# A change to a kernel

A Trainium2 kernel in raw Bass. Each change is traced through the code before it is run; then its result is given, and at the end why.

## The inputs

The reference program's inputs, by name, type and shape:

~~~text
x: float32 [8, 512, 256]
ctx_768: float32 [8, 64, 192]
L0_xattn_ln1_w: float32 [256]
L0_xattn_ln1_b: float32 [256]
L0_xattn_ln2_w: float32 [192]
L0_xattn_ln2_b: float32 [192]
L0_xattn_ln3_w: float32 [256]
L0_xattn_ln3_b: float32 [256]
L0_xattn_Wq: float32 [256, 256]
L0_xattn_Wkv: float32 [192, 512]
L0_xattn_Wproj: float32 [256, 256]
L0_xattn_bproj: float32 [256]
L0_xattn_W1: float32 [256, 1024]
L0_xattn_b1: float32 [1024]
L0_xattn_W2: float32 [1024, 256]
L0_xattn_b2: float32 [256]
L1_xattn_Wq1: float32 [256, 1024]
L1_xattn_Wk1: float32 [256, 1024]
L1_xattn_Wv1: float32 [256, 1024]
L1_xattn_Wo1: float32 [1024, 256]
L1_xattn_bo1: float32 [256]
L1_xattn_Wq2: float32 [256, 1024]
L1_xattn_Wk2: float32 [192, 1024]
L1_xattn_Wv2: float32 [192, 1024]
L1_xattn_Wo2: float32 [1024, 256]
L1_xattn_bo2: float32 [256]
L1_xattn_Wp: float32 [256, 2048]
L1_xattn_bp: float32 [2048]
L1_xattn_Wf: float32 [1024, 256]
L1_xattn_bf: float32 [256]
L1_xattn_g1: float32 [256]
L1_xattn_b1: float32 [256]
L1_xattn_g2: float32 [256]
L1_xattn_b2: float32 [256]
L1_xattn_g3: float32 [256]
L1_xattn_b3: float32 [256]
~~~

## The kernel

This version passes the check below. Parts that the changes do not touch are left out, as marked.

~~~python
import numpy as np
import concourse.bass as bass
from concourse import mybir
from concourse.alu_op_type import AluOpType as ALU
from contextlib import ExitStack
FP = mybir.dt.float32
FR = mybir.dt.float32r
ACT = mybir.ActivationFunctionType
AX = mybir.AxisListType
NB, NT, C, CC, NK, FF = 8, 512, 256, 192, 64, 1024
EPS = 1e-5
P_LN1W, P_LN1B, P_LN2W, P_LN2B, P_LN3W, P_LN3B = 0, 2, 4, 6, 8, 10
P_G1, P_B1, P_G2, P_B2, P_G3, P_B3 = 12, 14, 16, 18, 20, 22
P_FB1, P_FBP, NPAR = 24, 32, 48
K_ID, K_M1, K_M2, K_M3, K_S1, K_S3, K_S4, NCON = 0, 128, 640, 1152, 1280, 1792, 1920, 2176
# ... lines 16 to 27 left out
class Line:
    def __init__(self, eng, sem):
        self.eng, self.sem, self.count, self.items, self.seen = eng, sem, 0, [], {}
    def wait(self, *marks):
        for m in marks:
            if m is None:
                continue
            sem, n = m
            if self.seen.get(sem.name, 0) >= n:
                continue
            self.seen[sem.name] = n
            self.items.append((0, self.eng.wait_ge, (sem, n), {}))
    def quiet(self, f, *a, **k):
        self.items.append((0, f, a, k))
    def do(self, f, *a, **k):
        self.items.append((1, f, a, k))
        self.count += 1
        return (self.sem, self.count)
    def last(self):
        return (self.sem, self.count)
# ... lines 48 to 55 left out
    def start(self, line, out, in_):
        line.items.append((16, line.eng.dma_start, (out, in_), {}))
        line.items[-1] = (0, start_dma, (line.eng, out, in_, self.sem), {})
        self.count += 16
        return (self.sem, self.count)
def start_dma(eng, out, in_, sem):
    eng.dma_start(out, in_).then_inc(sem, 16)
def build(nc, x, ctx_in, par, con, bias, wts, out):
    es = ExitStack()
    with es:
        R = es.enter_context(nc.sbuf_tensor("R", [128, NR], FR))
        F = es.enter_context(nc.sbuf_tensor("F", [128, NF], FP))
        PS = es.enter_context(nc.psum_tensor("PS", [128, 4096], FP))
        xs = nc.dram_tensor("xs", [NB, NT, C], FP, kind="Internal").ap()
        sd = nc.dram_tensor("sd", [4, 4096], FP, kind="Internal").ap()
# ... lines 71 to 73 left out
        act = Line(nc.scalar, sem("act_done"))
        dve = Line(nc.vector, sem("dve_done"))
        pool = Line(nc.gpsimd, sem("pool_done"))
        sp = Line(nc.sync, sem("sp_done"))
# ... lines 78 to 81 left out
        pt_c = Port(sem("const_in"))
        pt_b = Port(sem("bias_in"))
        pt_1 = [Port(sem(f"sum_in{i}")) for i in range(2)]
        pt_2 = [Port(sem(f"rec_out{i}")) for i in range(2)]
        pt_3 = [Port(sem(f"rec_in{i}")) for i in range(2)]
# ... lines 87 to 98 left out
            def take(self, *dims):
                off = self.at
                self.at += int(np.prod(dims))
                assert self.at <= self.size, (self.at, self.size)
                return shaped(self.a, off, dims)
        ra, fa = Area(R, NR), Area(F, NF)
        def pair(*dims):
            return ra.take(*dims), ra.take(*dims)
        def f32(ap):
            return ap.bitcast(FP)
        def bank(i, n=1):
            return PS[:, 512 * i:512 * (i + n)]
        free = [[] for _ in range(8)]
        def barrier():
            marks = [ln.last() for ln in (pe, act, dve, pool)] + [(p.sem, p.count) for p in ports if p.count]
            for ln in lines:
                ln.wait(*marks)
# ... lines 116 to 118 left out
        def one(o, l, r, start, stop, mark=False, share=False):
            f = pe.do if mark else pe.quiet
            return f(mm, o, l, r, start=start, stop=stop, skip_group_check=share)
        def mm3(o, L, Rr, start, stop, mark=False, share=False):
            one(o, L[0], Rr[0], start, False, share=share)
            one(o, L[0], Rr[1], False, False, share=share)
            return one(o, L[1], Rr[0], False, stop, mark, share=share)
        def rnd(line, o, i):
            if line is act:
                return act.do(nc.scalar.activation, o, i, ACT.Identity)
            if line is dve:
                return dve.do(nc.vector.tensor_copy, o, i)
            return pool.do(nc.gpsimd.tensor_scalar, o, i, 1.0, 1.0, ALU.mult, ALU.mult)
        def rest(line, o, i, hi):
            return line.do(line.eng.tensor_tensor, o, i, f32(hi), ALU.subtract)
        ident = fa.take(128)
        prm = fa.take(NPAR)
        ve = fa.take(4)
        rstd = fa.take(4)
        mhalf = fa.take(4)
        stt = fa.take(4, 6)
        mv = fa.take(4, 2)
# ... lines 141 to 147 stand in the diff
        c_in = pt_c.start(sp, ident, con[:, K_ID:K_ID + 128])
        c_in = pt_c.start(sp, prm, par)
        k_mh = pool.do(nc.gpsimd.memset, mhalf, -0.5)
        def view(t, b):
            return t[b].rearrange("(p q) c -> p q c", p=128)
        x_ready = {}
        x_free = [None] * 3
        sto = [None] * 3
        def load_x(b, src):
            sp.wait(x_free[b % len(X)], sto[b % len(X)])
            x_ready[b] = pt_x[b % len(X)].start(sp, X[b % len(X)], view(src, b))
# ... lines 159 to 165 stand in the diff
                m = dve.do(nc.vector.bn_stats, stt[:, q, :], src[:, q, 0:n])
            dve.wait(m)
            for q in range(4):
                m = dve.do(nc.vector.bn_aggr, mv[:, q, :], stt[:, q, :])
            dve.wait(m)
            m = dve.do(nc.vector.tensor_scalar, ve, mv[:, :, 1], EPS, None, ALU.add)
            pool.wait(m, k_mh)
            m = pool.do(nc.gpsimd.tensor_tensor, rstd, ve, mhalf, ALU.pow)
            dve.wait(m)
            for q in range(4):
                m = dve.do(nc.vector.tensor_scalar, xt[:, q, 0:n], src[:, q, 0:n], mv[:, q, 0:1],
                           rstd[:, q:q + 1], ALU.subtract, ALU.mult)
            return m
        def ln_a(b):
            ln["a"] = stats(X[b % len(X)], C, x_ready[b])
            pool.wait(ln["a"], b_in[0])
            x_ready[b] = pool.do(nc.gpsimd.tensor_tensor, X[b % len(X)], X[b % len(X)],
                                 brow.unsqueeze(1).to_broadcast([128, 4, C]), ALU.add)
        def ln_b(b0, wcol, bcol, ready):
            for k in range(2):
                pe.wait(ready, *free[b0 + k])
                for q in range(4):
# ... lines 188 to 204 stand in the diff
        def weights(names, stage):
            n_st = stage.shape[1] // 512
            used = [None] * n_st
            jobs = []
            for key, hi, lo in names:
                src = wts[key]
                rows, cols = src.shape
                for k in range((rows + 127) // 128):
                    n = min(128, rows - 128 * k)
                    for c0 in range(0, cols, 512):
                        w = min(512, cols - c0)
                        jobs.append((key, hi[0:n, k, c0:c0 + w], lo[0:n, k, c0:c0 + w],
                                     src[128 * k:128 * k + n, c0:c0 + w], n, w))
            done = {}
            for i, (key, hi, lo, src, n, w) in enumerate(jobs):
# ... lines 220 to 222 left out
                m = pt_w[s].start(sp, st, src)
                dve.wait(m)
                h = rnd(dve, hi, st)
                eng = pool if i % 3 == 0 else dve
                eng.wait(h)
                used[s] = rest(eng, lo, st, hi)
                done.setdefault(key, {})[eng is pool] = used[s]
# ... lines 230 to 272 stand in the diff
            sel = ra.take(4, 128)
            yd = pair(2, NB, 2, NK)
            yn = pair(2, NT)
            X.append(fa.take(4, C))
            m1f = fa.take(8, 64)
# ... lines 278 to 285 stand in the diff
            SR = [fa.take(32) for _ in range(2)]
            M = fa.take(4, 128)
            OF, SF, RS = fa.take(NT), fa.take(NT), fa.take(NT)
            q_s = [pair(NT) for _ in range(3)]
            k_s = [pair(512) for _ in range(3)]
            v_s = [pair(4, 128) for _ in range(3)]
            nm_s = ra.take(NT)
            P = pair(4, NT)
            o_s = [pair(NT) for _ in range(4)]
            take_bias(0)
            pt_c.start(sp, m1f, con[:, K_M1:K_M1 + 512].rearrange("p (a b) -> p a b", a=8))
            pt_c.start(sp, m2s, con[:, K_M2:K_M2 + 512].rearrange("p (a b) -> p a b", a=4))
            m = pt_c.start(sp, self_, con[:, K_S1:K_S1 + 512].rearrange("p (a b) -> p a b", a=4))
            cx = X[1][:, :, 0:CC]
            cin = pt_x[1].start(sp, cx, ctx_in.rearrange("b s c -> (b s) c").rearrange("(q p) c -> p q c", p=128))
            load_x(0, x)
            w = weights([("kv", *Wk), ("q", *Wq), ("proj", *Wp)], stage)
            dve.wait(m)
            rnd(dve, m2, m2s)
            c_ready = rnd(dve, sel, self_)
            z = dve.do(nc.vector.memset, M, 0.0)
            a = stats(cx, CC, cin)
            for k, n in ((0, 128), (1, 64)):
                pe.wait(a)
                for q in range(4):
# ... lines 311 to 317 stand in the diff
                h = rnd(dve, yn[0][0:n, k, :], xf[0:n, k, :])
                dve.wait(h)
                l = rest(dve, yn[1][0:n, k, :], xf[0:n, k, :], yn[0][0:n, k, :])
                dve.wait(l)
                for part in range(2):
# ... lines 323 to 330 stand in the diff
                    m = mm3(bank(2 + g), [v[0:n, k, 128 * g:128 * g + 128] for v in Wk],
                            [v[0:n, k, :] for v in yn], k == 0, k == 1, mark=(k == 1))
                act.wait(m)
                h = rnd(act, KT[0][:, g, :], bank(2 + g))
                dve.wait(h)
                kt_ready = rest(dve, KT[1][:, g, :], bank(2 + g), KT[0][:, g, :])
            ln_a(0)
            ln_b(6, P_LN1W, P_LN1B, ln["a"])
            n_ready = {0: ln_c()}
            for i in range(6):
                free[i] = [act.last()]
            NU = 2 * NB
            q_rdy, k_rdy, v_rdy, nm_rdy, o_rdy = {}, {}, {}, {}, {}
            s1_done, c_done, d_done = {}, {}, {}
            ex = {"n": 0, "st": [None, None]}
            p_rdy, p_free, pw = {}, {}, {}
            nmr = {"red": None}
            norm = {"of": None, "rs": None, "sq": None}
            vf = {"free": None}
            def A(w_):
                b, g = divmod(w_, 2)
                s = w_ % 3
                pe.wait(n_ready[b], *w["q"], *free[6])
# ... lines 354 to 358 left out
                act.wait(m, c_done.get(w_ - 3))
# ... lines 360 to 363 left out
                pool.wait(kt_ready, c_ready, c_done.get(w_ - 3))
# ... lines 365 to 368 left out
            def V(u):
                b, g = divmod(u, 2)
                s = u % 3
                if g == 0:
                    pe.wait(*w["kv"], *free[7])
                    for k, n in ((0, 128), (1, 64)):
                        m = mm3(bank(7)[:, 0:256], [v[0:n, k, b, :, :].rearrange("p a b -> p (a b)") for v in yd],
                                [v[0:n, k, 256:512] for v in Wk], k == 0, k == 1, mark=(k == 1))
                    act.wait(m, vf["free"])
                    h = rnd(act, VF[0], bank(7)[:, 0:256])
                    dve.wait(h)
                    vf["rdy"] = rest(dve, VF[1], bank(7)[:, 0:256], VF[0])
                    free[7] = [vf["rdy"]]
                pool.wait(vf["rdy"], d_done.get(u - 3))
                for part in range(2):
                    v_rdy[u] = vf["free"] = pool.do(
                        nc.gpsimd.tensor_tensor, v_s[s][part],
                        f32(VF[part])[:, 128 * g:128 * g + 128].unsqueeze(1).to_broadcast([128, 4, 128]),
                        m2f, ALU.mult)
            def B(u, q):
                s = u % 3
                bk = 6 + q % 2
                pe.wait(q_rdy[u], k_rdy[u], *free[bk])
                m = one(bank(bk), q_s[s][0][:, 128 * q:128 * q + 128], k_s[s][0], True, True, mark=True)
                dve.wait(m, nmr["red"], z)
                r = dve.do(nc.vector.tensor_reduce, M[:, q, 0:8], bank(bk).rearrange("p (a b) -> p a b", a=8),
                           AX.X, ALU.max)
                free[bk] = [r]
                nmr[q] = r
            def NM(u, bk=6):
                pe.wait(nmr[3], *free[bk])
                for q in range(4):
                    f = pe.do if q == 3 else pe.quiet
                    m = f(nc.tensor.transpose, bank(bk)[:, 128 * q:128 * q + 128], M[:, q, :], ident)
                nmr["red"] = m
                act.wait(m, c_done.get(u - 1))
                nm_rdy[u] = act.do(nc.scalar.activation, nm_s, bank(bk), ACT.Identity, scale=-1.0)
                free[bk] = [nm_rdy[u]]
            def Cc(t, j):
                s = t % 3
                bk = 2 * j
                pe.wait(q_rdy[t], k_rdy[t], *free[bk])
# ... lines 411 to 413 left out
                pe.wait(nm_rdy[t])
# ... lines 415 to 423 left out
            def Pj(t, j, n, e):
                pv = [v[:, 2 * j:2 * j + 2, :].rearrange("p a b -> p (a b)") for v in P]
                pool.wait(e, p_free.get(j))
# ... lines 427 to 431 left out
            def D(d, j):
                s = d % 3
                pe.wait(p_rdy[d, j], v_rdy[d])
# ... lines 435 to 443 left out
                if j == 1:
                    act.wait(m, norm["of"], norm["sq"])
                    e1 = act.do(nc.scalar.activation, SF, bank(5), ACT.Identity)
                    e2 = act.do(nc.scalar.activation, OF, bank(4), ACT.Identity)
# ... lines 448 to 450 left out
                    sp.wait(norm["rs"], e1)
                    m1 = pt_1[i].start(sp, SQ[i], SF[0:128:16, :])
                    norm["sq"] = m1
                    norm["m1", d] = m1
            def N1(d):
                i = d % 2
                dve.wait(norm["m1", d], norm.get(("sr", i)))
# ... lines 458 to 463 left out
                for h in range(8):
                    m3 = pt_3[i].start(sp, RS[16 * h:16 * h + 16, :],
                                       dr[512 * h:512 * h + 512].partition_broadcast(16))
                norm["m3", d] = m3
            def N2(d):
                s = d % 4
                dve.wait(norm["m3", d], norm["e2"], norm.get(("on", 0)))
                m = dve.do(nc.vector.tensor_tensor, OF, OF, RS, ALU.mult)
                norm["rs"] = m
                pool.wait(m, norm.get(("e", d - 4)))
                h = rnd(pool, o_s[s][0], OF)
                pool.wait(h)
                o_rdy[d] = rest(pool, o_s[s][1], OF, o_s[s][0])
                norm["of"] = o_rdy[d]
            for s in range(-2, NU + 3):
                t, u, w_, d = s, s + 1, s + 2, s - 1
                ok = lambda v: 0 <= v < NU
# ... lines 481 to 498 left out
                if ok(t):
                    e1 = Cc(t, 1)
# ... lines 501 to 518 left out
        def mlp(gated, bi, wcol, bcol, names, src, dst):
# ... lines 520 to 530 left out
            n_ready = {0: ln_c()}
            N = 8 * NB
            h_rdy, o_done, hfree, gfree = {}, {}, {}, {}
            per = 2 if gated else 1
            nb = {"n": 0}
            def up(n):
                b, m_ = divmod(n, 8)
                pe.wait(n_ready[b], *w[names[0]])
# ... lines 539 to 551 left out
                if gated:
                    act.wait(m, gfree.get(n - 3))
                    g = act.do(nc.scalar.activation, gf[s], bank(bks[1]), ACT.Gelu,
                               bias=prm[:, P_FBP + 8 + m_:P_FBP + 9 + m_])
                    dve.wait(g, hfree.get(n - 3))
# ... lines 557 to 560 left out
                else:
                    act.wait(m, hfree.get(n - 3))
# ... lines 563 to 565 left out
                pool.wait(h, o_done.get(n - 4))
# ... lines 567 to 569 left out
            def down(n):
# ... lines 571 to 575 left out
                for q in range(4):
                    o = bank(o0 + q // 2)[:, 256 * (q % 2):256 * (q % 2) + 256]
                    lhs = [v[:, 128 * q:128 * q + 128] for v in hs[n % 4]]
                    m = mm3(o, lhs, [v[:, m_, :] for v in W2], m_ == 0 and q % 2 == 0, m_ == 7,
                            mark=(q == 3), share=True)
                o_done[n] = m
                if m_ == 7:
                    dve.wait(m, x_ready[b])
                    for i in range(2):
                        xv = X[b % len(X)][:, 2 * i:2 * i + 2, :]
                        r = dve.do(nc.vector.tensor_tensor, xv,
                                   bank(o0 + i).rearrange("p (a c) -> p a c", a=2), xv, ALU.add)
                        free[o0 + i] = [r]
                    x_free[b % len(X)] = r
                    store_x(b, dst, r)
            for n in range(N + 2):
                if n < N:
                    up(n)
                    b, m_ = divmod(n, 8)
                    if b + 1 < NB:
                        if m_ == 2:
                            load_x(b + 1, src)
                        if m_ == 5:
                            ln_a(b + 1)
                        if m_ == 7:
                            k = nb["n"] % 4
                            b0 = k if k < 3 else 0
                            ln_b(b0, wcol, bcol, ln["a"])
                            n_ready[b + 1] = ln_c()
                if n >= 2:
                    down(n - 2)
# ... lines 607 to 617 stand in the diff
            pst = [wk[:, 1024 * i:1024 * i + 1024] for i in range(2)]
            OA, OB = wk[:, 2048:2560], wk[:, 2560:3072]
# ... lines 620 to 634 stand in the diff
            ln_b(6, P_G1, P_B1, ln["a"])
# ... lines 636 to 655 stand in the diff
                s = g % 2
                c0 = 128 * p
                pe.wait(n_ready[b], *w["v1"], *free[bk])
                for i in range(2):
                    kt = 2 * half + i
                    o = bank(bk)[:, 256 * i:256 * i + 256]
# ... lines 662 to 696 stand in the diff
                for q in range(4):
# ... lines 698 to 725 stand in the diff
                h = rnd(pool, P[0][:, j, :], pst[n])
                dve.wait(h)
                l = rest(dve, P[1][:, j, :], pst[n], P[0][:, j, :])
                p_rdy[t, j] = l
                ex["st"][n] = l
            def D(d, j):
                s = (d // 2) % 2
                i = d % 2
                pe.wait(p_rdy[d, j], v_rdy[d // 2, j // 2])
                if j == 0:
                    pe.wait(*free[4], *free[5])
                vh, vl = v_s[s]
                for h in range(2):
                    cs = slice(64 * h, 64 * h + 128)
                    ph, pl = [v[:, j, NT * h:NT * h + NT] for v in P]
                    m = mm3(bank(4 + h), (vh[:, j, i, cs], vl[:, j, i, cs]), (ph, pl), j == 0, j == 3,
# ... lines 742 to 754 stand in the diff
                    norm["m1", d] = pt_1[k].start(sp, SQ[k][64:128, :], OB[0:1, :])
                    norm["e2"] = e2
            def N1(d):
                k = d % 2
                dve.wait(norm["m1", d], norm.get(("m2", d - 2)))
                m = dve.do(nc.vector.reciprocal, SR[k], SQ[k])
                norm["r", d] = m
                sp.wait(m)
                dr = sd[k]
                m2 = pt_2[k].start(sp, dr[0:1024].rearrange("(p k) -> p k", k=8), SR[k])
                norm["m2", d] = m2
                sp.wait(m2, norm.get(("mul", d - 1)))
                for h in range(2):
                    m3 = pt_3[k].start(sp, RS[64 * h:64 * h + 64, :],
                                       dr[512 * h:512 * h + 512].partition_broadcast(64))
                norm["m3", d] = m3
            def N2(d):
                s = d % 2
                pool.wait(norm["m3", d], norm["e2"])
                m = pool.do(nc.gpsimd.tensor_tensor, OA, OA, RS, ALU.mult)
                norm["mul", d] = m
                pool.wait(m, e_done.get(d - 2))
# ... lines 777 to 821 stand in the diff
            cd = pair(2, NB, 2, NK)
            m3 = ra.take(128)
            sel = ra.take(2, 128)
            cT = (nh, nl)
            m3f = fa.take(128)
            selF = fa.take(2, 128)
            stage = fa.take(8 * 512)
            pst = [stage[:, 1024 * i:1024 * i + 1024] for i in range(1)]
            OF = stage[:, 1024:2048].rearrange("p (a b) -> p a b", a=2)
            SF = stage[:, 2048:3072].rearrange("p (a b) -> p a b", a=2)
            RS = stage[:, 3072:4096].rearrange("p (a b) -> p a b", a=2)
            M = fa.take(4, 128)
            KM, VM = fa.take(256), fa.take(256)
            SQ, SR = [fa.take(16) for _ in range(2)], [fa.take(16) for _ in range(2)]
            q_s = [pair(2, NT) for _ in range(2)]
            k_s = [pair(2, 128) for _ in range(3)]
            v_s = [pair(2, 128) for _ in range(4)]
            nm_s = ra.take(NT)
            P = pair(2, NT)
            o_s = [pair(NT) for _ in range(2)]
# ... lines 842 to 850 left out
            c_ready = rnd(dve, sel, selF)
# ... lines 852 to 871 left out
            n_ready = {0: ln_c()}
            for i in range(6):
                free[i] = [act.last(), dve.last()]
            NU = 4 * NB
            q_rdy, k_rdy, v_rdy, nm_rdy, o_rdy, norm = {}, {}, {}, {}, {}, {}
            c_done, d_done, e_done = {}, {}, {}
            p_rdy, p_free = {}, {}
# ... lines 879 to 881 left out
            def A(w_):
                b, v4 = divmod(w_, 4)
                s = w_ % 2
                for i in range(2):
                    p = 2 * v4 + i
                    pe.wait(n_ready[b], *w["q2"], *free[6 + i])
# ... lines 888 to 890 left out
                    act.wait(m, c_done.get(w_ - 2))
# ... lines 892 to 898 left out
                pe.wait(y, *w["v2"], *w["k2"], *free[7])
# ... lines 900 to 907 left out
                dve.wait(m, k_rdy.get(w_ - 1), c_ready)
# ... lines 909 to 913 left out
                pool.wait(m, c_done.get(w_ - 3))
# ... lines 915 to 917 left out
                dve.wait(v_rdy.get(w_ - 1))
# ... lines 919 to 922 left out
                pool.wait(m, d_done.get(w_ - 4))
# ... lines 924 to 926 left out
            def B(u, i):
                bk = 6 + i
                pe.wait(q_rdy[u], k_rdy[u], *free[bk])
                for q in range(4):
                    m = one(bank(bk)[:, 128 * q:128 * q + 128], q_s[u % 2][0][:, i, 128 * q:128 * q + 128],
                            k_s[u % 3][0][:, i, :], True, True, mark=(q == 3))
                dve.wait(m, nmr["red"], z)
                r = dve.do(nc.vector.tensor_reduce, M[:, :, 64 * i:64 * i + 64:32],
                           bank(bk).rearrange("p (q h k) -> p q h k", q=4, h=2), AX.X, ALU.max)
                free[bk] = [r]
                nmr["r"] = r
            def NM(u, bk):
                pe.wait(nmr["r"], *free[bk])
                for q in range(4):
                    f = pe.do if q == 3 else pe.quiet
                    m = f(nc.tensor.transpose, bank(bk)[:, 128 * q:128 * q + 128], M[:, q, :], ident)
                nmr["red"] = m
                act.wait(m, c_done.get(u - 1))
                nm_rdy[u] = act.do(nc.scalar.activation, nm_s, bank(bk), ACT.Identity, scale=-1.0)
                free[bk] = [nm_rdy[u]]
            def Cc(t):
                pe.wait(q_rdy[t], k_rdy[t], *free[0])
                for i in range(2):
                    mm3(bank(i), [v[:, i, :] for v in k_s[t % 3]], [v[:, i, :] for v in q_s[t % 2]], True, False)
                pe.wait(nm_rdy[t])
# ... lines 952 to 958 left out
            def Pj(t, e):
                pool.wait(e, d_done.get(t - 1))
# ... lines 961 to 963 left out
            def D(d):
                s = d % 4
                pe.wait(p_rdy[d], v_rdy[d])
                for i in range(2):
# ... lines 968 to 971 left out
                    ms = one(bank(bs), m3, pp[1], False, True, mark=True)
                    m = mm3(bank(bo), [v[:, i, :] for v in v_s[s]], pp, True, True, mark=True)
                    act.wait(ms, norm.get(("m1", d - 1)))
                    e1 = act.do(nc.scalar.activation, SF[:, i, :], bank(bs), ACT.Identity)
                    act.wait(m, o_rdy.get(d - 1))
                    e2 = act.do(nc.scalar.activation, OF[:, i, :], bank(bo), ACT.Identity)
                    free[bo], free[bs] = [e2], [e1]
                    k = d % 2
                    sp.wait(e1, norm.get(("r", d - 2)))
# ... lines 981 to 983 left out
            def N1(d):
                k = d % 2
                dve.wait(norm["m1", d], norm.get(("m2", d - 2)))
# ... lines 987 to 990 left out
                m2 = pt_2[k].start(sp, dr[0:2048].rearrange("(p k) -> p k", k=16), SR[k])
                norm["m2", d] = m2
                sp.wait(m2, norm.get(("mul", d - 1)))
# ... lines 994 to 997 left out
            def N2(d):
                dve.wait(norm["m3", d], norm["e2", d])
                m = dve.do(nc.vector.tensor_tensor, fl(OF), fl(OF), fl(RS), ALU.mult)
                norm["mul", d] = m
                pool.wait(m, e_done.get(d - 1))
                for i in range(2):
                    h = rnd(pool, o_s[i][0], OF[:, i, :])
                    pool.wait(h)
                    o_rdy[d] = rest(pool, o_s[i][1], OF[:, i, :], o_s[i][0])
            ok = lambda v: 0 <= v < NU
            for s in range(-2, NU + 4):
# ... lines 1009 to 1018 left out
                if ok(d):
                    D(d)
                if ok(t):
                    Pj(t, ec)
                if ok(u):
                    NM(u, 6)
                if ok(w_) and w_ % 4 == 0 and w_ > 0:
                    ln_b(6, P_G2, P_B2, ln["a"])
                    n_ready[w_ // 4] = ln_c()
                if ok(w_):
                    A(w_)
                if ok(d):
                    N1(d)
                e = s - 2
                if ok(e):
                    b, p = divmod(e, 4)
                    e_done[e] = o_proj(Wo, 2 * p, [o_s[0], o_s[1]], [o_rdy[e], *w["o2"]], b, p == 3, xs)
                if w_ % 4 == 3 and (w_ + 1) // 4 < NB:
                    load_x((w_ + 1) // 4, xs)
        def phase(f, *a):
# ... lines 1039 to 1045 stand in the diff
        for k in range(PHASES):
            if k == 0:
                phase(phase1)
            if k == 1:
                phase(mlp, False, 1, P_LN3W, P_LN3B, ("w1", "w2"), xs, xs)
            if k == 2:
                phase(phase3)
            if k == 3:
                phase(phase4)
            if k == 4:
                phase(mlp, True, 4, P_G3, P_B3, ("p", "f"), xs, out)
        block = es.enter_context(nc.Block())
        @block.sync
        def _(e):
            sp.play()
        @block.tensor
        def _(e):
            pe.play()
        @block.scalar
        def _(e):
            act.play()
        @block.vector
        def _(e):
            dve.play()
# ... lines 1070 to 1076 stand in the diff
      "o2": "L1_xattn_Wo2", "p": "L1_xattn_Wp", "f": "L1_xattn_Wf"}
_COLS = ["L0_xattn_ln1_w", "L0_xattn_ln1_b", "L0_xattn_ln2_w", "L0_xattn_ln2_b", "L0_xattn_ln3_w",
         "L0_xattn_ln3_b", "L1_xattn_g1", "L1_xattn_b1", "L1_xattn_g2", "L1_xattn_b2", "L1_xattn_g3",
         "L1_xattn_b3", "L0_xattn_b1", "L1_xattn_bp"]
_ROWS = ["L0_xattn_bproj", "L0_xattn_b2", "L1_xattn_bo1", "L1_xattn_bo2", "L1_xattn_bf"]
def _columns(v):
    n = (v.shape[0] + 127) // 128 * 128
    full = np.zeros((n,), v.dtype)
    full[:v.shape[0]] = v
    return full.reshape(n // 128, 128).T
def kernel(**inputs):
# ... lines 1088 to 1091 left out
    arrays = {"x": np.ascontiguousarray(a["x"]), "ctx": np.ascontiguousarray(a["ctx_768"]),
              "par": np.ascontiguousarray(np.concatenate([_columns(a[k]) for k in _COLS], axis=1)),
              "con": constants(),
# ... lines 1095 to 1103 left out
~~~

## The check

Each version is built for the chip and then run in the instruction-level simulator with its race detector on. The run must end, and the outputs must be finite and agree with the reference within bounds. A version can fail by a data race, a semaphore race, a deadlock, NaN or inf, wrong values, a read of memory that it has not written, or a refusal by the build. The simulator fills memory that was never written with NaN and refuses most reads of bytes that still belong to an earlier tile. The race detector takes semaphore waits and drains, with what follows from them, as order. Queue order serves between TensorE's matmuls and transposes, except in the row-tile case below; on another engine it does not order a compute instruction's write after an earlier compute instruction's read, whatever the distance. It also counts as data races, when nothing orders them, two engines on one PSUM bank and 32-partition quadrant, reads included; two matmuls from different row tiles of one tiling mode into one bank and quadrant; and two Pool instructions in which different Q7 cores both read or both write the same 16 partitions, the cores being counted from each operand's start partition. A wait on an engine's compute instruction covers its earlier compute instructions. Most reads of SBUF or PSUM bytes last written under another tensor's name are refused, padding included.

## Change 1, to the kernel above

~~~diff
--- before.py
+++ after.py
@@ -141,7 +141,7 @@
         X = [fa.take(4, C) for _ in range(2)]
         brow = fa.take(C)
         xt = fa.take(4, C)
-        xf = fa.take(2, NT)
+        xf = xt.rearrange("p a b -> p (a b)").rearrange("p (a b) -> p a b", a=2)
         nh = ra.take(2, NT)
         nl = ra.take(2, NT)
         f_base, r_base = fa.at, ra.at
@@ -159,7 +159,7 @@
         def store_x(b, dst, done):
             sp.wait(done)
             sto[b % len(X)] = pt_o[b % len(X)].start(sp, view(dst, b), X[b % len(X)])
-        ln = {"xt_free": None, "xf_free": None, "n_free": None}
+        ln = {"xt_free": None, "n_free": None}
         def stats(src, n, ready):
             dve.wait(ready, ln["xt_free"], c_in)
             for q in range(4):
@@ -188,17 +188,17 @@
                     f = pe.do if q == 3 else pe.quiet
                     m = f(nc.tensor.transpose, bank(b0 + k)[:, 128 * q:128 * q + 128],
                           xt[:, q, 128 * k:128 * k + 128], ident)
-                act.wait(m, ln["xf_free"])
+            act.wait(m)
+            for k in range(2):
                 ln["b"] = act.do(nc.scalar.activation, xf[:, k, :], bank(b0 + k), ACT.Identity,
                                  scale=prm[:, wcol + k:wcol + k + 1], bias=prm[:, bcol + k:bcol + k + 1])
                 free[b0 + k] = [ln["b"]]
-            ln["xt_free"] = m
         def ln_c():
             pool.wait(ln["b"], ln["n_free"])
             m = rnd(pool, nh, xf)
             pool.wait(m)
-            ln["xf_free"] = rest(pool, nl, xf, nh)
-            return ln["xf_free"]
+            ln["xt_free"] = rest(pool, nl, xf, nh)
+            return ln["xt_free"]
         b_in = [None]
         def take_bias(i):
             b_in[0] = pt_b.start(sp, brow, bias[i].partition_broadcast(128))
@@ -230,43 +230,24 @@
             return {k: list(v.values()) for k, v in done.items()}
         def o_proj(W, wk, slots, ready, b, last, dst, b0=6):
             for half in range(2):
-                bk = b0 + half
-                pe.wait(*free[bk], *ready)
-                for q in (2 * half, 2 * half + 1):
-                    o = bank(bk)[:, 256 * (q % 2):256 * (q % 2) + 256]
-                    for i, (oh, ol) in enumerate(slots):
-                        m = mm3(o, (oh[:, 128 * q:128 * q + 128], ol[:, 128 * q:128 * q + 128]),
-                                (W[0][:, wk + i, :], W[1][:, wk + i, :]), i == 0, i == 1,
-                                mark=(i == 1))
-                xv = X[b % len(X)][:, 2 * half:2 * half + 2, :]
-                dve.wait(m, x_ready[b])
-                r = dve.do(nc.vector.tensor_tensor, xv, bank(bk).rearrange("p (a c) -> p a c", a=2), xv, ALU.add)
-                free[bk] = [r]
-            x_ready[b] = r
+                m = o_half(W, wk, slots, ready, b, half, b0 + half)
             if last:
-                store_x(b, dst, r)
-                x_free[b % len(X)] = r
+                store_x(b, dst, x_ready[b])
+                x_free[b % len(X)] = x_ready[b]
             return m
-        def recips(i, rows, SQ, SR, RS, evac):
-            sp.wait(*evac)
-            for src, dst in rows:
-                m1 = pt_1[i].start(sp, dst, src)
-            dve.wait(m1)
-            m = dve.do(nc.vector.reciprocal, SR, SQ)
-            sp.wait(m)
-            k = SQ.shape[1]
-            d = sd[i, 0:128 * k]
-            m2 = pt_2[i].start(sp, d.rearrange("(p k) -> p k", k=k), SR)
-            sp.wait(m2)
-            nh_ = 128 * k // 512
-            per = 128 * RS.shape[1] // nh_ if len(RS.shape) == 3 else 128 // nh_
-            for h in range(nh_):
-                if len(RS.shape) == 3:
-                    dst = RS[per * (h % 2):per * (h % 2) + per, h // 2, :]
-                else:
-                    dst = RS[per * h:per * h + per, :]
-                m3 = pt_3[i].start(sp, dst, d[512 * h:512 * h + 512].partition_broadcast(per))
-            return m3
+        def o_half(W, wk, slots, ready, b, half, bk):
+            pe.wait(*free[bk], *ready)
+            for q in (2 * half, 2 * half + 1):
+                o = bank(bk)[:, 256 * (q % 2):256 * (q % 2) + 256]
+                for i, (oh, ol) in enumerate(slots):
+                    m = mm3(o, (oh[:, 128 * q:128 * q + 128], ol[:, 128 * q:128 * q + 128]),
+                            (W[0][:, wk + i, :], W[1][:, wk + i, :]), i == 0, i == 1, mark=(i == 1))
+            xv = X[b % len(X)][:, 2 * half:2 * half + 2, :]
+            dve.wait(m, x_ready[b])
+            x_ready[b] = dve.do(nc.vector.tensor_tensor, xv,
+                                bank(bk).rearrange("p (a c) -> p a c", a=2), xv, ALU.add)
+            free[bk] = [x_ready[b]]
+            return m
         def phase1():
             Wq, Wk, Wp = pair(2, 256), pair(2, 512), pair(2, 256)
             m2 = ra.take(4, 128)
@@ -278,8 +259,8 @@
             KT = pair(2, NT)
             VF = pair(C)
             stage = fa.take(4 * 512)
-            self_ = xf[:, 0, :].rearrange("p (a b) -> p a b", a=4)
-            m2s = xf[:, 1, :].rearrange("p (a b) -> p a b", a=4)
+            self_ = X[2][:, 0:2, :].rearrange("p a b -> p (a b)").rearrange("p (a b) -> p a b", a=4)
+            m2s = X[2][:, 2:4, :].rearrange("p a b -> p (a b)").rearrange("p (a b) -> p a b", a=4)
             m2f = f32(m2)
             pst = [stage[:, 1024 * i:1024 * i + 1024] for i in range(2)]
             SQ = [fa.take(32) for _ in range(2)]
@@ -311,7 +292,8 @@
                     f = pe.do if q == 3 else pe.quiet
                     m = f(nc.tensor.transpose, bank(k)[0:n, 128 * q:128 * q + 128],
                           xt[:, q, 128 * k:128 * k + n], ident)
-                act.wait(m, c_ready)
+            act.wait(m)
+            for k, n in ((0, 128), (1, 64)):
                 m = act.do(nc.scalar.activation, xf[0:n, k, :], bank(k)[0:n, :], ACT.Identity,
                            scale=prm[0:n, P_LN2W + k:P_LN2W + k + 1], bias=prm[0:n, P_LN2B + k:P_LN2B + k + 1])
                 dve.wait(m)
@@ -323,8 +305,9 @@
                     for d in range(2):
                         y = dve.do(nc.vector.tensor_copy, yd[part][0:n, k, :, d, :],
                                    f32(yn[part])[0:n, k, :].rearrange("p (b s) -> p b s", b=NB))
-            ln["xt_free"], ln["xf_free"] = pe.last(), l
+            ln["xt_free"] = l
             x_free[1] = a
+            x_free[2] = c_ready
             for g in range(2):
                 pe.wait(y, *w["kv"])
                 for k, n in ((0, 128), (1, 64)):
@@ -607,11 +590,8 @@
         def phase3():
             Wq, Wk, Wv = pair(2, 1024), pair(2, 1024), pair(2, 1024)
             Wo = pair(8, C)
-            sel = ra.take(128)
-            q_s = [pair(NT) for _ in range(3)]
-            k_s = [pair(NT) for _ in range(3)]
+            ka, kb, qa, qb = [[[ra.take(NT) for _ in range(2)] for _ in range(2)] for _ in range(4)]
             v_s = [pair(4, 2, 192) for _ in range(2)]
-            nm_s = ra.take(NT)
             P = pair(4, 2 * NT)
             o_s = [pair(NT) for _ in range(2)]
             wk = fa.take(6 * 512)
@@ -620,15 +600,19 @@
             RS = fa.take(NT)
             M = fa.take(4, 128)
             SQ, SR = [fa.take(8) for _ in range(2)], [fa.take(8) for _ in range(2)]
+            top, low = slice(0, 64), slice(64, 128)
             take_bias(2)
-            m = pt_c.start(sp, M, con[:, K_S3:K_S3 + 128].unsqueeze(1).to_broadcast([128, 4, 128]))
             load_x(0, xs)
             w = weights([("q1", *Wq), ("k1", *Wk), ("v1", *Wv), ("o1", *Wo)], wk)
-            dve.wait(m)
-            m = rnd(dve, sel, M[:, 0, :])
-            dve.wait(m)
             z = dve.do(nc.vector.memset, M, 0.0)
             for i in range(2):
+                for h in range(2):
+                    dve.do(nc.vector.memset, f32(qb[i][h])[low, :], 0.0)
+                    k0 = dve.do(nc.vector.memset, f32(kb[i][h])[low, :], 0.0)
+            dve.wait(k0)
+            for i in range(2):
+                for h in range(2):
+                    k0 = dve.do(nc.vector.memset, f32(kb[i][h])[64:65, :], 1.0)
                 pool.do(nc.gpsimd.memset, f32(v_s[i][0][:, :, :, 64:128]), 1.0)
                 v0 = pool.do(nc.gpsimd.memset, f32(v_s[i][1][:, :, :, 64:128]), 0.0)
             ln_a(0)
@@ -636,20 +620,44 @@
             n_ready = {0: ln_c()}
             NU = 8 * NB
             q_rdy, k_rdy, v_rdy, nm_rdy, o_rdy, norm = {}, {}, {}, {}, {}, {}
-            c_done, d_done, p_rdy, p_free, e_done = {}, {}, {}, {}, {}
+            c_done, p_rdy, p_free, e_done = {}, {}, {}, {}
             ex = {"n": 0, "st": [None, None]}
             nmr = {"red": None}
-            def proj(W, slot, bk, u, rdy):
+            identity = ACT.Identity
+            def QK(u, b0):
                 b, p = divmod(u, 8)
-                pe.wait(n_ready[b], *w["q1"], *w["k1"], *free[bk])
-                for k in range(2):
-                    m = mm3(bank(bk), [v[:, k, 128 * p:128 * p + 128] for v in W],
-                            [nh[:, k, :], nl[:, k, :]], k == 0, k == 1, mark=(k == 1))
-                act.wait(m, c_done.get(u - 3))
-                h = rnd(act, slot[0], bank(bk))
-                dve.wait(h)
-                rdy[u] = rest(dve, slot[1], bank(bk), slot[0])
-                free[bk] = [rdy[u]]
+                i = u % 2
+                pe.wait(n_ready[b], *w["q1"], *w["k1"])
+                ms = []
+                for n, W in enumerate((Wq, Wk)):
+                    pe.wait(*free[b0 + n])
+                    for k in range(2):
+                        m = mm3(bank(b0 + n), [v[:, k, 128 * p:128 * p + 128] for v in W],
+                                [nh[:, k, :], nl[:, k, :]], k == 0, k == 1, mark=(k == 1))
+                    ms.append(m)
+                    if n == 0:
+                        act.wait(m, c_done.get(u - 2))
+                        for h in range(2):
+                            src = bank(b0)[64 * h:64 * h + 64, :]
+                            hi = act.do(nc.scalar.activation, qa[i][h][top, :], src, identity)
+                            q2 = act.do(nc.scalar.activation, qa[i][h][low, :], src, identity)
+                            dve.wait(hi)
+                            r = dve.do(nc.vector.tensor_tensor, qb[i][h][top, :], src,
+                                       f32(qa[i][h])[top, :], ALU.subtract)
+                        q_rdy[u] = [q2, r]
+                        free[b0] = [q2, r]
+                    else:
+                        act.wait(m)
+                        for h in range(2):
+                            src = bank(b0 + 1)[64 * h:64 * h + 64, :]
+                            hi = act.do(nc.scalar.activation, ka[i][h][top, :], src, identity)
+                            pool.wait(hi, k0)
+                            k2 = rnd(pool, kb[i][h][top, :], f32(ka[i][h])[top, :])
+                            dve.wait(hi)
+                            r = dve.do(nc.vector.tensor_tensor, ka[i][h][low, :], src,
+                                       f32(ka[i][h])[top, :], ALU.subtract)
+                        k_rdy[u] = [k2, r]
+                        free[b0 + 1] = [hi, r]
             def V(u, bk):
                 b, p = divmod(u - u % 2, 8)
                 g, half = u // 2, u % 2
@@ -662,35 +670,28 @@
                     for k in range(2):
                         m = mm3(o, [nh[:, k, 128 * kt:128 * kt + 128], nl[:, k, 128 * kt:128 * kt + 128]],
                                 [v[:, k, c0:c0 + 256] for v in Wv], k == 0, k == 1, mark=(k == 1))
-                ln["v"] = m
                 if p == 6 and half == 1:
                     ln["n_free"] = m
-                act.wait(m, p_free.get((2 * g - 3, 2 * half + 1)), v0)
+                act.wait(m, p_free.get((2 * g - 3, 3)), v0)
                 src = bank(bk).rearrange("p (t a e) -> p t a e", t=2, a=2)
-                hs_, ls_ = [], []
                 for e in range(2):
-                    for i in range(2):
-                        dst = v_s[s][0][:, 2 * half + i, :, 128 * e:128 * e + 64]
-                        h = act.do(nc.scalar.activation, dst, src[:, i, :, 64 * e:64 * e + 64], ACT.Identity)
-                dve.wait(h)
-                for e in range(2):
-                    for i in range(2):
-                        dst = v_s[s][1][:, 2 * half + i, :, 128 * e:128 * e + 64]
-                        r = rest(dve, dst, src[:, i, :, 64 * e:64 * e + 64],
-                                 v_s[s][0][:, 2 * half + i, :, 128 * e:128 * e + 64])
+                    h = act.do(nc.scalar.activation, v_s[s][0][:, 2 * half:2 * half + 2, :, 128 * e:128 * e + 64],
+                               src[:, :, :, 64 * e:64 * e + 64], identity)
+                    dve.wait(h)
+                    r = rest(dve, v_s[s][1][:, 2 * half:2 * half + 2, :, 128 * e:128 * e + 64],
+                             src[:, :, :, 64 * e:64 * e + 64],
+                             v_s[s][0][:, 2 * half:2 * half + 2, :, 128 * e:128 * e + 64])
                 v_rdy[g, half] = r
                 free[bk] = [r]
-            def B(u, q):
-                s = u % 3
-                pe.wait(q_rdy[u], k_rdy[u], *free[6], *free[7])
+            def B(u, q, b0):
+                i = u % 2
+                pe.wait(*q_rdy[u], *k_rdy[u], *free[b0], *free[b0 + 1])
                 for h in range(2):
-                    r = slice(64 * h, 64 * h + 64)
-                    m = one(bank(6 + h), q_s[s][0][r, 128 * q:128 * q + 128], k_s[s][0][r, :], True, True,
-                            mark=(h == 1))
+                    m = one(bank(b0 + h), qa[i][h][:, 128 * q:128 * q + 128], ka[i][h], True, True, mark=(h == 1))
                 dve.wait(m, nmr["red"], z)
-                r = dve.do(nc.vector.tensor_reduce, M[:, q, 0:128:64], bank(6, 2).rearrange("p (a b) -> p a b", a=2),
+                r = dve.do(nc.vector.tensor_reduce, M[:, q, 0:128:64], bank(b0, 2).rearrange("p (a b) -> p a b", a=2),
                            AX.X, ALU.max)
-                free[6], free[7] = [r], [r]
+                free[b0], free[b0 + 1] = [r], [r]
                 nmr[q] = r
             def NM(u, bk):
                 pe.wait(nmr[3], *free[bk])
@@ -698,28 +699,26 @@
                     f = pe.do if q == 3 else pe.quiet
                     m = f(nc.tensor.transpose, bank(bk)[:, 128 * q:128 * q + 128], M[:, q, :], ident)
                 nmr["red"] = m
-                act.wait(m, c_done.get(u - 1))
-                nm_rdy[u] = act.do(nc.scalar.activation, nm_s, bank(bk), ACT.Identity, scale=-1.0)
+                act.wait(m, c_done.get(u - 2), k0)
+                for h in range(2):
+                    nm_rdy[u] = act.do(nc.scalar.activation, qb[u % 2][h][64:65, :],
+                                       bank(bk)[64 * h:64 * h + 1, :], identity, scale=-1.0)
                 free[bk] = [nm_rdy[u]]
             def Cc(t, j):
-                s = t % 3
-                bk = 2 * (j % 2)
-                pe.wait(q_rdy[t], k_rdy[t], *free[bk])
-                rr = [slice(0, 64), slice(64, 128)]
+                i = t % 2
                 kk = slice(128 * j, 128 * j + 128)
-                (qh, ql), (kh, kl) = q_s[s], k_s[s]
-                for n, (a, b_) in enumerate(((kh, qh), (kh, ql), (kl, qh))):
-                    for h in range(2):
-                        one(bank(bk + h), a[rr[h], kk], b_[rr[h], :], n == 0, False)
+                pe.wait(*q_rdy[t], *k_rdy[t], *free[0])
+                for h in range(2):
+                    one(bank(h), ka[i][h][:, kk], qa[i][h], True, False)
                 pe.wait(nm_rdy[t])
                 for h in range(2):
-                    m = one(bank(bk + h), sel[rr[h], :], nm_s[rr[h], :], False, True, mark=(h == 1))
+                    m = one(bank(h), kb[i][h][:, kk], qb[i][h], False, True, mark=(h == 1))
                 c_done[t] = m
                 n = ex["n"] % 2
                 ex["n"] += 1
                 act.wait(m, ex["st"][n])
-                e = act.do(nc.scalar.activation, pst[n], bank(bk, 2), ACT.Exp, scale=0.125)
-                free[bk] = [e]
+                e = act.do(nc.scalar.activation, pst[n], bank(0, 2), ACT.Exp, scale=0.125)
+                free[0] = [e]
                 return n, e
             def Pj(t, j, n, e):
                 pool.wait(e, p_free.get((t - 1, j)))
@@ -742,13 +741,13 @@
                             mark=(h == 1))
                 p_free[d, j] = m
                 if j == 3:
-                    act.wait(m, o_rdy.get(d - 1))
                     k = d % 2
-                    act.wait(norm.get(("m1", d - 1)))
-                    act.do(nc.scalar.activation, OB[64:65, :], bank(4)[64:65, :], ACT.Identity)
-                    e1 = act.do(nc.scalar.activation, OB[0:1, :], bank(5)[0:1, :], ACT.Identity)
-                    act.do(nc.scalar.activation, OA[0:64, :], bank(4)[0:64, :], ACT.Identity)
-                    e2 = act.do(nc.scalar.activation, OA[64:128, :], bank(5)[64:128, :], ACT.Identity)
+                    act.wait(m, norm.get(("m1", d - 1)))
+                    act.do(nc.scalar.activation, OB[64:65, :], bank(4)[64:65, :], identity)
+                    e1 = act.do(nc.scalar.activation, OB[0:1, :], bank(5)[0:1, :], identity)
+                    act.wait(o_rdy.get(d - 1))
+                    act.do(nc.scalar.activation, OA[0:64, :], bank(4)[0:64, :], identity)
+                    e2 = act.do(nc.scalar.activation, OA[64:128, :], bank(5)[64:128, :], identity)
                     free[4] = free[5] = [e2]
                     sp.wait(e1, norm.get(("r", d - 2)))
                     pt_1[k].start(sp, SQ[k][0:64, :], OB[64:65, :])
@@ -777,45 +776,53 @@
                 h = rnd(pool, o_s[s][0], OA)
                 pool.wait(h)
                 o_rdy[d] = rest(pool, o_s[s][1], OA, o_s[s][0])
+            def E(e, half, bk):
+                b, p = divmod(e, 8)
+                e_done[e] = e_done[e - 1] = o_half(Wo, p - 1, o_s, [o_rdy[e], *w["o1"]], b, half, bk)
+                if p == 7 and half == 1:
+                    store_x(b, xs, x_ready[b])
+                    x_free[b % len(X)] = x_ready[b]
             ok = lambda v: 0 <= v < NU
-            for s in range(-2, NU + 3):
-                t, u, w_, d = s, s + 1, s + 2, s - 1
+            for s in range(-1, NU + 4):
+                t, u, d = s, s + 1, s - 1
+                b, p = divmod(max(t, 0), 8)
                 for j in range(4):
                     if ok(t):
                         ne = Cc(t, j)
-                    if ok(u) and j < 2:
-                        B(u, 2 * j)
-                    if ok(w_) and j == 2:
-                        proj(Wq, q_s[w_ % 3], 6, w_, q_rdy)
-                        proj(Wk, k_s[w_ % 3], 7, w_, k_rdy)
-                    if ok(w_) and j == 3:
-                        V(w_, 7)
+                    if ok(u) and j == 0:
+                        QK(u, 2)
+                    if ok(u) and j == 1:
+                        V(u, 6)
+                    if ok(u) and j == 2:
+                        B(u, 1, 6)
+                    if ok(u) and j == 3:
+                        B(u, 3, 6)
+                    if j == 3:
+                        e = s - 2 if s % 2 else s - 3
+                        if e >= 0 and e < NU and e % 2 == 1:
+                            E(e, (s - e) - 2, 2)
+                        if ok(u):
+                            NM(u, 6)
                     if ok(d):
                         D(d, j)
                     if ok(t):
                         Pj(t, j, *ne)
+                    if ok(u) and j == 1:
+                        B(u, 0, 2)
+                    if ok(u) and j == 2:
+                        B(u, 2, 2)
                     if ok(d - 1) and j == 0:
                         N1(d - 1)
-                    if ok(d - 1) and j == 2:
+                    if ok(d - 1) and (j == 2 and (d - 1) % 2 == 1 or j == 3 and (d - 1) % 2 == 0):
                         N2(d - 1)
-                    if ok(u) and j < 2:
-                        B(u, 2 * j + 1)
-                    if ok(u) and j == 3:
-                        NM(u, 6)
-                e = s - 2
-                if ok(e) and e % 2 == 1:
-                    b, p = divmod(e, 8)
-                    m = o_proj(Wo, p - 1, [o_s[0], o_s[1]], [o_rdy[e], *w["o1"]], b, p == 7, xs)
-                    e_done[e] = e_done[e - 1] = m
-                b, p = divmod(t, 8)
-                if t >= 0 and b + 1 < NB:
-                    if p == 2:
-                        load_x(b + 1, xs)
-                    if p == 3:
-                        ln_a(b + 1)
-                    if p == 5:
+                    if j == 2 and p == 6 and t >= 0 and b + 1 < NB:
                         ln_b(6, P_G1, P_B1, ln["a"])
                         n_ready[b + 1] = ln_c()
+                if t >= 0 and b + 1 < NB:
+                    if p == 3:
+                        load_x(b + 1, xs)
+                    if p == 4:
+                        ln_a(b + 1)
         def phase4():
             Wq, Wo = pair(2, 1024), pair(8, C)
             Wk, Wv = pair(2, 1024), pair(2, 1024)
@@ -1039,7 +1046,7 @@
             ra.at, fa.at = r_base, f_base
             f(*a)
             barrier()
-            ln["xt_free"] = ln["xf_free"] = ln["n_free"] = None
+            ln["xt_free"] = ln["n_free"] = None
             x_ready.clear()
             x_free[:] = sto[:] = [None] * 3
             del X[2:]
@@ -1070,7 +1077,7 @@
         @block.gpsimd
         def _(e):
             pool.play()
-NR, NF, PHASES = 41600, 11600, 5
+NR, NF, PHASES = 43500, 9696, 5
 _W = {"kv": "L0_xattn_Wkv", "q": "L0_xattn_Wq", "proj": "L0_xattn_Wproj", "w1": "L0_xattn_W1",
       "w2": "L0_xattn_W2", "q1": "L1_xattn_Wq1", "k1": "L1_xattn_Wk1", "v1": "L1_xattn_Wv1",
       "o1": "L1_xattn_Wo1", "q2": "L1_xattn_Wq2", "k2": "L1_xattn_Wk2", "v2": "L1_xattn_Wv2",
~~~

### Trace

1. Hunks in order.
 - `xf` becomes a [128, 2, 512] view of `xt`, and `ln["xf_free"]` goes.
 - `ln_b` moves `act.wait(m)` after both transposes. `ln_c` now sets `xt_free`.
 - `o_proj` is split into `o_half`, and `recips` is deleted.
 - In phase1, `self_` and `m2s` move into X[2], the ACT wait is moved, `xt_free` becomes `l`, and `x_free[2] = c_ready`.
 - phase3 drops `sel` and `nm_s`. It adds `ka, kb, qa, qb` in R (double-buffered per head), memsets, `QK` on banks 2 and 3, `V` on bank 6, `B` on pairs 2/3 and 6/7, a per-head `NM`, a two-matmul `Cc` on banks 0 and 1, a reordered drain in `D`, `E` per half, and a new schedule.
 - `phase` resets fewer keys. NR is 43500 and NF is 9696.

2. Space. R plus F is 53196 words per partition, or 212784 bytes. The Trainium skill (SBUF page) calls about 208 KiB usable, so this fits closely.
 R in phase3: 2048 (nh, nl) + 12288 + 4096 (Wo) + 8192 (ka to qb, 16 × 512) + 6144 (v_s) + 8192 (P) + 2048 (o_s) = 43008, below 43500.
 F in phase1: 3548 for the common part, then 1024 + 512 + 2048 + 64 + 64 + 512 + 1536 gives 9308, below 9696.
 The mlp allocation is left out, so its sum cannot be formed.

3. Does the `xf` alias let ACT overwrite `xt` while PE still reads it? In `ln_b` the last `m` is the eighth transpose. `act.wait(m)` stands before the first `xf` write, and a wait on PE covers its earlier instructions. Going the other way, `stats` writes `xt` only after `dve.wait(ready, ln["xt_free"], c_in)`, and `xt_free` is the Pool `rest` that reads `xf` last. Both directions are held.
 The context path does the same: ACT waits for the k = 1 transposes, and `xt_free = l` is the last DVE subtraction read.

4. `self_` and `m2s` in X[2]: X.append stands above them, so the index exists. The DMA is awaited by `dve.wait(m)`, and `c_ready` is the later of the two DVE roundings. `load_x(2)` waits on `x_free[2] = c_ready`. The refill is ordered.

5. Arithmetic of the new `Cc`. `qa` holds qh on both halves; `ka` holds kh on top and kl below. The first product is therefore kh·qh + kl·qh.
 `qb` holds ql on top, row 64 the negated maximum and zeros in rows 65 to 127. `kb` holds kh on top, 1.0 in row 64 and zeros below. The second product is kh·ql − max.
 These are the three terms the old code had, plus the shift. Zeros are written before the ones (`dve.wait(k0)` between them). `NM` waits on the final `k0`, and Pool waits on `k0` before `kb` top. All 128 rows are initialised before use.

6. Operand rules. DVE in `QK` reads one PSUM input and one SBUF input, so the rule on two SBUF inputs does not arise. All the Pool operands here start at partition 0. ACT moves from partitions 0–63 to 64–127; both starts are multiples of 32. No refusal is visible.

7. `QK` for the first trip: s = −1, u = 0, b0 = 2, n = 0. PE leaves q in bank 2, and ACT waits on `m`. For h = 0, `src` is bank 2, partitions 0–63. ACT gets `hi` (`qa[0][0][top]` from `src`), say count a, and then `q2` (`qa[0][0][low]` from the same `src`), count a + 1. Then `dve.wait(hi)` asks for act_done ≥ a only, and DVE's `tensor_tensor` reads `src` for `qb[0][0][top]`.
 Is anything placed between `q2` and that DVE read? DVE has waited for a, not a + 1, and `q2` has no wait on DVE. ACT reads bank 2 quadrants 0 and 1 for `q2` while DVE may read bank 2 quadrants 0 and 1. The PSUM page of the Trainium skill says ScalarE reads against VectorE reads of one bank and quadrant collide, reads included. The check counts this as a data race.

8. Could `wait` have been strengthened by an earlier one, so that DVE already stands past `q2`? `q2` is the newest ACT instruction at that point, so no earlier mark can include it. The item played is exactly `wait_ge(act_done, a)`. For h = 1 the same pair meets on quadrants 2 and 3. It recurs for each of the 64 units, and the middle and last trips are the same code.

9. K half, n = 1: one ACT read per h, then `dve.wait(hi)`. The next ACT read is of the other 64 partitions, and Pool reads SBUF only. No conflict here, which contrasts with step 7.

10. `V(0, 6)`: e = 0, ACT reads all 128 partitions of bank 6 (`src[:, :, :, 0:64]`); `dve.wait(h)`; DVE `rest` reads the same bank. Then e = 1 gives ACT a second read of bank 6, with no wait on that `rest`. The removed code made all the ACT reads before the single `dve.wait(h)`. Now the second ACT read and the first DVE read are unordered on one bank, in all four quadrants. Disjoint columns do not help, as the rule is by bank and quadrant. This is a second fault of the same sort.

11. Buffer reuse: `act.wait(m, c_done.get(u - 2))` precedes every `qa` write and ACT's `ka` top write, the `qb` top, `kb` top and `ka` low writes follow `hi` on DVE or Pool, and `NM` has its own wait on `c_done.get(u - 2)` before ACT writes `qb` row 64, so reuse is ordered after the reads in `Cc(u - 2)`.
 `E`: s odd gives e = s − 2, half 0; s even gives e = s − 3, half 1. For e = 63 that is s = 65 and 66, within NU + 3 = 67. N2 for an odd unit runs at j = 2, before `E` at j = 3. N2 for an even unit runs after half 1 has set `e_done`. The marks read exist by then, and no cycle appears.

12. Weighing. The build looks accepted as far as the lines show; phase1's aliases hold and the new algebra is right. In phase3 the first unit has ACT's `q2` and DVE's subtraction on bank 2 in the same quadrants with only `hi` awaited. `V` repeats the fault on bank 6. Both are unordered on every schedule, since no semaphore joins them. The values themselves would be right, so the forecast is that the race detector objects first, to a PSUM bank conflict.

Verdict before the run: it fails with a data race (chance of passing: 4 in 100).

### Result

The version failed with a data race.

~~~text
PsumBankConflict: PSUM bank conflict (core 0): DVE READ(PS) and the earlier Activation READ(PS) both use PSUM bank 2, partitions 0-31, and nothing orders them: the earlier instruction is Activation instruction #208 and engine DVE is only synchronized with Activation instructions through #207.
Prior Instruction I-16514 : ACT Activation out=[dt.float32r@R_set+2806528:[[43500, 64], [1, 512]]] in=[dt.float32@PS_set+1024:[[4096, 64], [1, 512]], 0, 1, 0] func=ActivationFunctionType.Identity  update:S[act_done]++1
Current Instruction I-20517 : DVE TensorTensor wait:S[act_done]>=207 out=[dt.float32r@R_set+24576:[[43500, 64], [1, 512]]] in=[dt.float32@PS_set+1024:[[4096, 64], [1, 512]], dt.float32@R_set+22528:[[43500, 64], [1, 512]]] op=AluOpType.subtract  update:S[dve_done]++1
  F
~~~

## Trying a fix

Steps 7 and 10. Activation #208 is `q2`; DVE is synchronized only through #207, `hi`, on bank 2, partitions 0-31. `V` repeats the slip on bank 6. Separately, even `N2(d - 1)` is issued after `D(d, 3)` has overwritten `OA`; it must precede it.

~~~diff
--- before.py
+++ after.py
@@ -642,5 +642,5 @@
                             hi = act.do(nc.scalar.activation, qa[i][h][top, :], src, identity)
                             q2 = act.do(nc.scalar.activation, qa[i][h][low, :], src, identity)
-                            dve.wait(hi)
+                            dve.wait(q2)
                             r = dve.do(nc.vector.tensor_tensor, qb[i][h][top, :], src,
                                        f32(qa[i][h])[top, :], ALU.subtract)
@@ -678,5 +678,6 @@
                     h = act.do(nc.scalar.activation, v_s[s][0][:, 2 * half:2 * half + 2, :, 128 * e:128 * e + 64],
                                src[:, :, :, 64 * e:64 * e + 64], identity)
-                    dve.wait(h)
+                dve.wait(h)
+                for e in range(2):
                     r = rest(dve, v_s[s][1][:, 2 * half:2 * half + 2, :, 128 * e:128 * e + 64],
                              src[:, :, :, 64 * e:64 * e + 64],
@@ -802,4 +803,6 @@
                         if e >= 0 and e < NU and e % 2 == 1:
                             E(e, (s - e) - 2, 2)
+                        if ok(d - 1) and (d - 1) % 2 == 0:
+                            N2(d - 1)
                         if ok(u):
                             NM(u, 6)
@@ -814,5 +817,5 @@
                     if ok(d - 1) and j == 0:
                         N1(d - 1)
-                    if ok(d - 1) and (j == 2 and (d - 1) % 2 == 1 or j == 3 and (d - 1) % 2 == 0):
+                    if ok(d - 1) and j == 2 and (d - 1) % 2 == 1:
                         N2(d - 1)
                     if j == 2 and p == 6 and t >= 0 and b + 1 < NB:
~~~

DVE now starts after the last ACT read of the same quadrants, in `QK` and in `V`. The hidden fault is closed too: even `N2` stands after `E`, so `e_done` exists, and before `D(d, 3)`, so `o_rdy.get(d - 1)` and the older `e2` are real marks. Every added wait names an earlier instruction, so no cycle arises, and no space is added. The left-out lines and a further hidden bank conflict remain the risk. Chance of passing: 84 in 100.

The patched version passed the check.

The run confirms that the version with all the edits passes; it was not run on a chip. No run tested the `V` edit or the `N2` move alone, so neither is proven by a run. The patch cures the fault. It gives up the unsafe overlap of ACT's and DVE's reads of one bank and quadrant, and, with the `N2` move, ACT's overwriting of `OA` before Pool has used it. It keeps the change's layout. For unit 0, `e_done.get(d - 2)` is still None, harmlessly: `o_s[0]` has no earlier reader.

## Why change 1 failed

The deciding rule is the check's: two engines on one bank and quadrant need an order, reads included. The old `proj` had one ACT read, `rnd(act, slot[0], bank(bk))`, before its wait, and the old `V` made all its ACT reads first.

A chip would be at risk as well: the Trainium skill's PSUM page reports `PSUM_COLLISION` and mostly wrong data for such colliding readers. This kernel on a chip: not run.

The trace in hindsight. Step 7 decided it, with bank, engines and quadrants as reported; step 8 rightly ruled out an earlier covering mark. Step 10's second fault, in `V` on bank 6, was real in the code but not reached; the patched version lacks it.

Step 11, "The marks read exist by then", is false for `D`: in the failing version, at j = 3, `D(d, 3)` is issued before `N2(d - 1)` for even d − 1. At s = 2, `o_rdy.get(0)` is None. ACT may overwrite `OA`, and `N2(0)` waits on unit 1's `norm["e2"]`.

Step 12, "The values themselves would be right", is therefore false: unit 1's `OA` is multiplied by unit 0's `RS` (not run).

Step 2 left the mlp sum open; the build succeeded.

To carry over. When an evacuation gains a second read of the same PSUM bank and quadrants on one engine, check that it is ordered against every access by another engine there: either the other engine's wait covers that read as well as the one that produced its data, or the read itself waits for the other engine. When a loop body is reordered, check that each `.get(...)` mark that guards a real earlier use is set before the call that reads it; `None` is harmless only where there is no such use or something else already orders it.
